# A change to a kernel

A Trainium2 kernel in raw Bass. Each change is traced through the code before it is run; then its result is given, and at the end why.

## The inputs

From the reference program:

~~~python
kernel_name = 'mk_gnn_resnorm_d2_gnn_r32_1b0e1d'
~~~

The reference program's inputs, by name, type and shape:

~~~text
x: float32 [3125, 128]
src: int32 [53125]
dst: int32 [53125]
edge_type_3: int32 [53125]
edge_weight: float32 [53125]
L0_gnn_W_self1: float32 [128, 150]
L0_gnn_W_neigh1: float32 [128, 150]
L0_gnn_b1: float32 [150]
L0_gnn_W_self2: float32 [150, 128]
L0_gnn_W_neigh2: float32 [150, 128]
L0_gnn_b2: float32 [128]
L1_gnn_W: float32 [3, 128, 128]
L1_gnn_gamma: float32 [128]
L1_gnn_beta: float32 [128]
L1_gnn_running_mean: float32 [128]
L1_gnn_running_var: float32 [128]
~~~

## The kernel

This version passes the check below. Parts that the changes do not touch are left out, as marked.

~~~python
from contextlib import ExitStack
import numpy as np
import concourse.bass as bass
from concourse import mybir
F32 = mybir.dt.float32
F16 = mybir.dt.float16
BF16 = mybir.dt.bfloat16
I32 = mybir.dt.int32
ALU = mybir.AluOpType
ACT = mybir.ActivationFunctionType
AX = mybir.AxisListType
P = 125
SLOTS = 5
BANK = 512
ROUND = 12582912.0
J = 18
PLACES = 128
JP = J + J % 2
ROWS = 128
WINDOW_SHARES = (9, 18)
SIGNS = 12
DEPTH = 4
TYPE_STEP = 128
WEIGHT_SCALE = 64.0
BUILD_BANKS = 3
LAG = 2
RANKS = 128
X_LIMIT, WEIGHT_LIMIT, BIAS_LIMIT, EDGE_LIMIT = 32.0, 0.2, 16.0, 500.0
LOW = 2048.0
def gnn_block(nc, x, edges, ew, w_self1, w_neigh1, b1, w_self2, w_neigh2, b2,
              w_rel, gamma, beta, run_mean, run_var, out):
    E = edges.shape[1]
    src, dst, etype = (edges[k, 0:E] for k in range(3))
    N, F = x.shape
    H = w_self1.shape[1]
    R = w_rel.shape[0]
    LISTS = edges.shape[0]
    GATHERED, HIGH, LOWER, FULL, DENSE = (k * BANK for k in (3, 4, 5, 6, 7))
    TILES, CHUNKS = N // P, E // P
    H2 = H - F
    TRIPS = CHUNKS // SLOTS
    DTRIPS = TILES // SLOTS
    ACC = TILES * F
    BANKS = -(-ACC // BANK)
    WINDOW = ROWS * J
    COLS = TILES * J
    KEYS = TILES + 1
    BUCKETS = KEYS * TILES
    HALF = BUCKETS // 2
    RING = KEYS // 2
    PAIRS = TILES // 2
    XW = 2 * F + 2
    FIELDS = 4
    SLOT_WORDS = TILES * FIELDS * KEYS // 2
    SPLIT = (14, KEYS - 14)
    GROUPS = -(-TILES // 4)
    assert N == TILES * P and E == CHUNKS * P and TRIPS * SLOTS == CHUNKS and DTRIPS * SLOTS == TILES
    assert H * WEIGHT_LIMIT * (2 * F * X_LIMIT * WEIGHT_LIMIT + BIAS_LIMIT) < 65504
    assert KEYS * J <= BANK and HALF <= BANK and KEYS % 2 == 0
    with ExitStack() as ctx:
        def sb(name, shape, dt=F32):
            return ctx.enter_context(nc.sbuf_tensor(name, shape, dt))
        def sem(name):
            return ctx.enter_context(nc.semaphore(name))
        def sems(name, n=SLOTS):
            return [sem(f"{name}{k}") for k in range(n)]
# ... lines 67 to 71 left out
                def cut(shape, dt=F32):
                    n = 1
                    for d in shape[1:]:
                        n *= d
                    words = -(-n * mybir.dt.size(dt) // 4)
                    assert at[0] + words <= size // 4, (name, shape)
                    ap = whole[0:shape[0], at[0]:at[0] + words]
                    at[0] += words
                    if dt != F32:
                        ap = ap.bitcast(dt)
                    ap = ap[:, 0:n]
                    if len(shape) == 3:
                        ap = ap.rearrange("p (a b) -> p a b", b=shape[2])
                    if len(shape) == 4:
                        ap = ap.rearrange("p (a b c) -> p a b c", b=shape[2], c=shape[3])
                    return ap
                return cut
            return cutter
        g_table = nc.dram_tensor("g_table", (N, F), F32).ap()
        y_table = nc.dram_tensor("y_table", (R * N, F), F32).ap()
        rows_dram = nc.dram_tensor("rows_dram", (ROWS, COLS), I32).ap()
        slots_dram = nc.dram_tensor("slots_dram", (RANKS, SLOT_WORDS), F32).ap()
        scales_dram = nc.dram_tensor("scales_dram", (ROWS, 2 * COLS), F32).ap()
        ps = ctx.enter_context(nc.psum_tensor("ps", [128, 8 * BANK], F32))
        acc = ps
        DEG = BANKS * BANK
        x_sb = sb("x_sb", [P, TILES, F])
# ... lines 99 to 118 left out
        pairs = region("pairs", 2 * PLACES * KEYS * 2)
        slots = region("slots", 11264)
        adj = big()([P, TILES, TILES * P], BF16)
        xhl = features()([P, TILES, XW], F16)
        ghl = pairs()([P, TILES, 2 * F], F16)
        cut = big()
# ... lines 125 to 129 left out
        tile_limits = cut([P, SIGNS])
        win = cut([ROWS, LISTS, COLS], I32)
        win_w = cut([ROWS, TILES, J])
        bucket = cut([ROWS, KEYS, COLS], F16)
        before = cut([ROWS, KEYS, COLS], F16)
        bucket_of = cut([ROWS, COLS + 1], F16)[:, 0:COLS]
        rank_iota = cut([ROWS, RANKS, JP], F16)
        rank_hot = cut([ROWS, SLOTS, RANKS * JP], F16)
        rank = cut([ROWS, TILES, JP], F16)
        values = cut([ROWS, FIELDS, COLS], F16)
        record = cut([ROWS, SLOTS, FIELDS * KEYS * JP], F16)
        lower = cut([ROWS, ROWS], F16)
        ident_h = cut([ROWS, ROWS], F16)
        ones_h = cut([ROWS, ROWS], F16)
# ... lines 144 to 148 left out
        src_n, dst_n, src_hi, src_lo, dst_hi, dst_lo, tile_of, is_in, is_self, typ_n, is_r1 = (
            cut([ROWS, COLS]) for _ in range(11))
        rel_row = cut([ROWS, COLS], I32)
        cut = pairs()
        both_hot = [cut([RANKS, 2, PLACES * w], BF16) for w in SPLIT]
        cut = slots()
# ... lines 155 to 157 left out
        x_low = pairs()([P, TILES * F])
        is_out = pairs()([128, TILES * F])
        cut = slots()
# ... lines 161 to 166 left out
        cut = features()
# ... lines 168 to 170 left out
        cut = big()
# ... lines 172 to 176 left out
        FREED = -(-(TILES * F + 3 * COLS + SLOT_WORDS + 4 * F) * 4 // (N * 2))
# ... lines 178 to 194 left out
        cut = big()
# ... lines 196 to 204 left out
        cut = slots()
# ... lines 206 to 208 left out
        cut = features()
        g_g_sb = cut([P, TILES, F])
        cut = pairs()
# ... lines 212 to 220 left out
        cut = big(2 * TILES * F + 12 * CHUNKS + N + P + SLOTS * (1 + F))
# ... lines 222 to 225 left out
        DST_IN, X_IN, W_IN, WINW_IN = (sem(n) for n in ("DST_IN", "X_IN", "W_IN", "WINW_IN"))
        WIN_IN = sems("WIN_IN", 3)
        consts = sem("consts")
        ident_made = sem("ident_made")
        dve_step = sem("dve_step")
# ... lines 231 to 235 left out
        buckets_marked = sem("buckets_marked")
# ... lines 237 to 241 left out
        ranks_parts = sem("ranks_parts")
# ... lines 243 to 252 left out
        high_ready = sem("high_ready")
        pairs_ready = sem("pairs_ready")
# ... lines 255 to 343 left out
        def bank(k, a=0, b=BANK):
            return ps[:, k * BANK + a:k * BANK + b]
        def nth(trip, k):
            return trip * SLOTS + (k + 1 - SLOTS)
        def one(t):
            return bass.ds(t, 1)
        def conv_bank(k, a=0, b=BANK):
            return bank(k + 1, a, b)
        def pipeline(eng, step, peeled=1):
            def trip(i, first=False, last=False):
                for k in range(SLOTS + (DEPTH if last else 0)):
                    back = lambda d, k=k: (i * SLOTS + (k - d), (k - d) % SLOTS, i + (k - d) // SLOTS)
                    has = lambda d, k=k: (not first or k - d >= 0) and (not last or k - d < SLOTS)
                    step(back, has)
            trip(0, first=True)
            for i in range(1, peeled):
                trip(i)
            with eng.Fori(peeled, DTRIPS - 1) as i:
                trip(i)
            trip(DTRIPS - 1, last=True)
        def previous_use(b, ring):
            return b - ring + 1 if b >= ring else max(c for c in range(KEYS) if c % ring == b) - KEYS + 1
        def window_loads(eng, queue, first, end):
            eng.wait_ge(starts_ready, 1)
            def window(t, start):
                eng.dma_start(win[:, :, bass.ds(t * J, J)],
                              edges[:, bass.ds(start, WINDOW)].rearrange("a (p j) -> p a j", j=J)).then_inc(WIN_IN[queue], 16)
            at = lambda t: eng.value_load(start_i[0:1, one(t)], min_val=0, max_val=E - WINDOW)
            triples = (end - first) // 3
            with eng.Fori(0, triples) as i:
                for t, start in [(i * 3 + (first + n), at(i * 3 + (first + n))) for n in range(3)]:
                    window(t, start)
            for t in range(first + 3 * triples, end):
                window(t, at(t))
        @block.sync
        def _(sp):
# ... lines 380 to 393 left out
            with sp.If(fits):
# ... lines 395 to 402 left out
                def store_rows(i):
                    for k in range(SLOTS):
                        sp.wait_ge(y_kept, nth(i + 2, k))
                        sp.dma_start(
                            y_table.rearrange("(r n) f -> n r f", r=R)[bass.ds((i * SLOTS + k) * P, P), :, :],
                            y_slot[:, k, :].rearrange("p (r f) -> p r f", r=R)).then_inc(y_stored[k], 16)
# ... lines 409 to 421 left out
                with sp.Fori(0, PAIRS) as q:
                    sp.wait_ge(out_ready, q * 2 + 2)
                    sp.dma_start(nodes[:, bass.ds(q * 2, 2), :], result[:, bass.ds(q * 2, 2), :]).then_inc(out_stored[0], 16)
                sp.wait_ge(out_ready, TILES)
                sp.dma_start(nodes[:, TILES - 1, :], result[:, TILES - 1, :]).then_inc(out_stored[0], 16)
                sp.wait_ge(out_stored[0], 16 * (PAIRS + 1))
            with sp.Else():
# ... lines 429 to 448 left out
                sp.wait_ge(any_normed, 2)
                sp.dma_start(out.rearrange("(t p) f -> p t f", p=P), x_sb[:]).then_inc(any_out_stored, 16)
                sp.wait_ge(any_out_stored, 16)
        @block.gpsimd
        def _(pool):
            def iota(out_ap, pattern, base=0):
                return nc.gpsimd.iota(out_ap, pattern=pattern, base=base, channel_multiplier=0,
                                      allow_small_or_imprecise_dtypes=True)
            iota(tile_limits, [[-P, SIGNS]]).then_inc(limits_made, 1)
            pool.wait_ge(limits_made, 1)
            nc.gpsimd.tensor_scalar(tile_limits, tile_limits, 0.5, None, ALU.add).then_inc(limits_made, 1)
            nc.gpsimd.memset(eps[:], 1e-5)
            nc.gpsimd.memset(ones_f, 1.0)
# ... lines 462 to 466 left out
            nc.gpsimd.memset(xhl[:, :, 2 * F:XW], 1.0)
            nc.gpsimd.memset(ident[:], 0.0).then_inc(consts, 1)
            iota(tile_of.rearrange("p (t j) -> p t j", j=J), [[1, TILES], [0, J]]).then_inc(consts, 1)
            pool.wait_ge(consts, 2)
            nc.gpsimd.affine_select(out=ident[:], in_=ident[:], compare_op=ALU.not_equal, fill=1.0, base=0,
                                    pattern=[[-1, 128]], channel_multiplier=1)
            nc.gpsimd.affine_select(out=ident_h, in_=ident_h, compare_op=ALU.not_equal, fill=1.0, base=0,
                                    pattern=[[-1, ROWS]], channel_multiplier=1)
            nc.gpsimd.affine_select(out=lower, in_=lower, compare_op=ALU.is_gt, fill=0.0, base=0,
                                    pattern=[[1, ROWS]], channel_multiplier=-1).then_inc(ident_made, 1)
            window_loads(pool, 2, WINDOW_SHARES[1], TILES)
            with pool.Fori(0, TILES) as t:
                start = pool.value_load(start_i[0:1, one(t)], min_val=0, max_val=E - WINDOW)
                pool.dma_start(win_w[:, one(t), :].rearrange("p a j -> p (a j)"),
                               ew[bass.ds(start, WINDOW)].rearrange("(p j) -> p j", j=J)).then_inc(WINW_IN, 16)
            iota(rank_iota, [[1, RANKS], [0, JP]]).then_inc(ident_made, 1)
            iota(place_iota[:], [[1, PLACES], [0, 2]], base=1).then_inc(ident_made, 1)
            pool.wait_ge(flag_ready, 1)
            fits = pool.value_load(flag_i[0:1, 0:1], min_val=0, max_val=1)
            with pool.If(fits):
                pool.wait_ge(sums2_ready, nth(DTRIPS, SLOTS - 1))
                iota(place_f, [[1, P]], base=1).then_inc(place_made, 1)
                for k in range(SLOTS):
                    pool.wait_ge(y_stored[k], 16 * DTRIPS)
                def gather(q, u, fresh):
                    pool.wait_ge(idx_ready, q + 1)
                    if not fresh:
                        pool.wait_ge(tile_done, q - 1)
                    pool.sem_inc(issued, 1)
                    for j in range(J):
                        pool.indirect_dma_start(
                            out=feat_t[:, u, j * F:(j + 1) * F], out_offset=None, in_=y_table,
                            in_offset=bass.IndirectOffsetOnAxis(ap=idx_t[:, u, j:j + 1], axis=0)).then_inc(landed[u], 16)
                for q in range(2):
                    gather(q, q, True)
# ... lines 502 to 505 left out
            with pool.Else():
# ... lines 507 to 509 left out
                for layer, table in enumerate((x, g_table, y_table)):
                    if layer == 1:
                        for k in range(SLOTS):
                            pool.wait_ge(any_g_stored[k], 16 * DTRIPS)
                    if layer == 2:
                        for k in range(SLOTS):
                            pool.wait_ge(any_y_stored[k], 16 * DTRIPS)
                    with pool.Fori(layer * TRIPS, (layer + 1) * TRIPS) as i:
                        for k in range(SLOTS):
                            pool.wait_ge(any_idx_ready, nth(i + 1, k))
                            pool.wait_ge(any_chunk_done, nth(i + 1, k))
                            pool.sem_inc(any_issued, 1)
                            pool.indirect_dma_start(
                                out=g_feat[:, k, :], out_offset=None, in_=table,
                                in_offset=bass.IndirectOffsetOnAxis(ap=g_idx[:, k:k + 1], axis=0)).then_inc(any_landed[k], 16)
        @block.scalar
        def _(act):
# ... lines 527 to 529 left out
                nc.scalar.activation(signs, dst_all, ACT.Sign, bias=tile_limits[:, t:t + 1],
                                     accum_out=sign_sums[:, t:t + 1]).then_inc(signs_summed, 1)
                act.wait_ge(signs_summed, t)
            act.wait_ge(X_IN, 16)
            act.wait_ge(consts, 1)
            nc.scalar.activation(xhl[:, :, 0:F], x_sb[:], ACT.Copy).then_inc(high_ready, 1)
            window_loads(act, 1, WINDOW_SHARES[0], WINDOW_SHARES[1])
            act.wait_ge(flag_ready, 1)
            fits = act.value_load(flag_i[0:1, 0:1], min_val=0, max_val=1)
            with act.If(fits):
# ... lines 540 to 545 left out
                with act.Fori(0, DTRIPS) as i:
                    for k in range(SLOTS):
                        act.wait_ge(sorted_out, nth(i + 2, k))
                        copy(buckets[:, one(i * SLOTS + k), :],
                             ps[:, k * BANK:k * BANK + FIELDS * KEYS].rearrange("p (a f) -> p a f", a=1)).then_inc(sorted_kept, 1)
                act.wait_ge(rows_saved, 48)
                with act.Fori(0, TILES) as t:
# ... lines 553 to 561 left out
                def first_conv(back, has):
                    if has(0):
                        t, k, _ = back(0)
                        act.wait_ge(g_ready, t + 1)
                        copy(row_x[0:P, k, :], x_sb[:, one(t), :].rearrange("p a f -> p (a f)")).then_inc(row_ready, 1)
                    if has(1):
                        t, k, _ = back(1)
# ... lines 569 to 605 left out
                def feed(q, u, fresh):
                    if not fresh:
                        act.wait_ge(tile_done, q - 1)
                    copy(idx_t[:, u, :], rows_in[:, bass.ds(q * (2 * J), J)]).then_inc(idx_ready, 1)
# ... lines 610 to 613 left out
                def copy_sums(q, fresh):
                    act.wait_ge(block_used, q * KEYS + KEYS)
                    if not fresh:
                        act.wait_ge(dense_done, q)
                    copy(sum_high, ps[:, HIGH:HIGH + 2 * P])
                    nc.scalar.activation(dense_sums[:, 2, :], ps[:, FULL:FULL + P], ACT.Copy,
                                         scale=1.0 / WEIGHT_SCALE).then_inc(sums_copied, 1)
                def roots(q):
                    act.wait_ge(var3_ready, q * 2 + 2)
                    nc.scalar.activation(rstd[:, 0:2], mv[:, 0:2, 1], ACT.Sqrt, bias=eps[0:P, :]).then_inc(root3_ready, 1)
# ... lines 624 to 647 left out
            with act.Else():
                def feed(layer, rows):
                    with act.Fori(0, TRIPS) as i:
                        for k in range(SLOTS):
                            act.wait_ge(any_chunk_done, nth(i + 1 + TRIPS * layer, k))
                            nc.scalar.copy(g_idx[:, k:k + 1], rows[:, bass.ds(i * SLOTS + k, 1)]).then_inc(any_idx_ready, 1)
# ... lines 654 to 658 left out
                nc.scalar.copy(g_wrT[:].rearrange("p r f -> p (r f)"), acc[:, DEG:DEG + R * F]).then_inc(any_wr_kept, 1)
                act.wait_ge(X_IN, 16)
                act.wait_ge(W_IN, 16 * 9)
                act.wait_ge(any_mean_ready, 1)
                with act.Fori(0, DTRIPS) as i:
                    for k in range(SLOTS):
                        act.wait_ge(any_turned, nth(i + 1, k))
                        nc.scalar.copy(g_row_x[:, k, :], x_sb[:, bass.ds(i * SLOTS + k, 1), :])
                        nc.scalar.copy(g_row_m[:, k, :], g_mean_sb[:, bass.ds(i * SLOTS + k, 1), :]).then_inc(any_rows_ready, 1)
                    for k in range(SLOTS):
                        act.wait_ge(any_turned, nth(i + 2, k))
# ... lines 670 to 681 left out
                with act.Fori(0, DTRIPS) as i:
                    for k in range(SLOTS):
                        act.wait_ge(any_turned1, nth(i + 1, k))
                        nc.scalar.copy(g_row_x[:, k, :], x_sb[:, bass.ds(i * SLOTS + k, 1), :]).then_inc(any_rows1_ready, 1)
                    for k in range(SLOTS):
                        act.wait_ge(any_turned1, nth(i + 2, k))
# ... lines 688 to 696 left out
        def _(dve):
            V = nc.vector
            steps = [0]
            def step(instruction):
                steps[0] += 1
                instruction.then_inc(dve_step, 1)
                dve.wait_ge(dve_step, steps[0])
# ... lines 704 to 709 left out
            step(V.tensor_scalar(before_lim[:, 1:SIGNS], sign_sums[:, 1:SIGNS], -0.5, CHUNKS / 2, ALU.mult, ALU.add))
            V.memset(rank, 0.0).then_inc(starts_counted, 1)
            dve.wait_ge(starts_summed, 1)
            V.tensor_scalar(start_i[:], ps[0:1, 7 * BANK:7 * BANK + TILES], float(E - WINDOW), None,
                            ALU.min).then_inc(starts_ready, 1)
            dve.wait_ge(high_ready, 1)
            xl = x_low.rearrange("p (t f) -> p t f", f=F)
            step(V.tensor_tensor(xl, x_sb[:], xhl[:, :, 0:F], ALU.subtract))
            V.tensor_scalar(xhl[:, :, F:2 * F], xl, LOW, None, ALU.mult).then_inc(pairs_ready, 1)
            def count_outside(c, checks, limit):
                n, width = checks.shape
                step(V.tensor_scalar(is_out[0:n, 0:width], checks, limit, None, ALU.is_gt, ALU.add,
                                     accum_out=outside[0:n, 2 * c:2 * c + 1]))
                step(V.tensor_scalar(is_out[0:n, 0:width], checks, -limit, None, ALU.is_lt, ALU.add,
                                     accum_out=outside[0:n, 2 * c + 1:2 * c + 2]))
            dve.wait_ge(pairs_ready, 1)
            step(V.memset(outside, 0.0))
            count_outside(0, x_sb[:].rearrange("p t f -> p (t f)"), X_LIMIT)
            for queue, tiles in enumerate(np.diff((0, *WINDOW_SHARES, TILES)).tolist()):
                dve.wait_ge(WIN_IN[queue], 16 * tiles)
            dve.wait_ge(consts, 2)
            V.tensor_copy(src_n, win[:, 0, :])
            V.tensor_copy(typ_n, win[:, 2, :])
            step(V.tensor_copy(dst_lo, win[:, 1, :]))
# ... lines 734 to 745 left out
            step(V.tensor_tensor(dst_n, dst_n, is_self, ALU.mult))
            step(V.tensor_tensor(dst_n, dst_n, src_hi, ALU.add))
            step(V.scalar_tensor_tensor(out=bucket_of, in0=dst_n, scalar=1.0, in1=is_in, op0=ALU.add, op1=ALU.mult))
            for b in range(KEYS):
                mark = V.tensor_scalar(bucket[:, b, :], bucket_of, float(b + 1), None, ALU.is_equal)
            mark.then_inc(buckets_marked, 1)
            dve.wait_ge(W_IN, 16 * 9)
            checked = ((w1s[:], WEIGHT_LIMIT), (w1n[:], WEIGHT_LIMIT),
                       (w2[:], WEIGHT_LIMIT), (w2t[:], WEIGHT_LIMIT), (b1a[:], BIAS_LIMIT), (b1b[:], BIAS_LIMIT))
            for c, (checks, limit) in enumerate(checked):
                count_outside(c + 1, checks, limit)
            marks = bucket.rearrange("p b (t j) -> p (b t) j", j=J)
            ahead = before.rearrange("p b (t j) -> p (b t) j", j=J)
            dve.wait_ge(prefixes_counted, 1)
            for h in range(2):
                step(V.tensor_copy(ahead[:, h * HALF:(h + 1) * HALF, 0:1],
                                   ps[0:ROWS, (2 + h) * BANK:(2 + h) * BANK + HALF].rearrange("p (c a) -> p c a", a=1)))
            for j in range(1, J):
                step(V.tensor_tensor(ahead[:, :, j], ahead[:, :, j - 1], marks[:, :, j - 1], ALU.add))
            V.tensor_tensor(before, before, bucket, ALU.mult).then_inc(ranks_parts, 1)
            dve.wait_ge(WINW_IN, 16 * TILES)
            count_outside(len(checked) + 1, win_w.rearrange("p t j -> p (t j)"), EDGE_LIMIT)
            V.tensor_copy(outside_h, outside).then_inc(limits_checked, 1)
# ... lines 769 to 772 left out
            step(V.tensor_scalar(src_n, win_w.rearrange("p t j -> p (t j)"), 1.0, 0.5, ALU.add, ALU.mult))
            V.tensor_tensor(src_n, src_n, is_r1, ALU.mult).then_inc(dve_step, 1)
            steps[0] += 1
            step(V.tensor_scalar(is_r1, is_r1, -1.0, 1.0, ALU.mult, ALU.add))
            V.tensor_tensor(src_n, src_n, is_r1, ALU.add).then_inc(numbers_ready, 1)
            dve.wait_ge(numbers_ready, 1)
            V.tensor_scalar(values[:, 0, :], src_lo, 1.0, None, ALU.add)
            V.scalar_tensor_tensor(out=values[:, 1, :], in0=typ_n, scalar=float(TYPE_STEP), in1=dst_lo,
                                   op0=ALU.mult, op1=ALU.add)
            step(V.tensor_scalar(values[:, 2, :], src_n, WEIGHT_SCALE, None, ALU.mult))
            step(V.scalar_tensor_tensor(out=values[:, 3, :], in0=src_n, scalar=WEIGHT_SCALE, in1=values[:, 2, :],
                                        op0=ALU.mult, op1=ALU.subtract))
            dve.wait_ge(buckets_counted, 1)
            step(V.tensor_copy(flag_row, ps[0:1, 0:2 * BANK].rearrange("p (b c) -> p b c", b=2)[:, :, 0:HALF]))
            dve.wait_ge(limits_summed, 1)
# ... lines 788 to 797 left out
            with dve.If(fits):
                for k in range(SLOTS):
                    dve.sem_inc(bank_free, 1)
                dve.wait_ge(ranks_summed, 1)
                step(V.tensor_copy(rank[:, :, 0:J], ps[0:ROWS, 7 * BANK:7 * BANK + COLS].rearrange("p (t j) -> p t j", j=J)))
                dve.wait_ge(ident_made, 2)
                with dve.Fori(0, DTRIPS) as i:
                    for k in range(SLOTS):
                        dve.wait_ge(sorted_out, nth(i + 1, k))
                        V.tensor_tensor(rank_hot[:, k, :].rearrange("p (r j) -> p r j", j=JP), rank_iota,
                                        rank[:, one(i * SLOTS + k), :].broadcast_to([ROWS, RANKS, JP]),
                                        ALU.is_equal)
                        here = bass.ds((i * SLOTS + k) * J, J)
                        V.tensor_tensor(
                            record[:, k, :].rearrange("p (f b j) -> p f b j", b=KEYS, j=JP)[:, :, :, 0:J],
                            bucket[:, :, here].rearrange("p (a b) j -> p a b j", a=1).broadcast_to([ROWS, FIELDS, KEYS, J]),
                            values[:, :, here].rearrange("p f (a j) -> p f a j", a=1).broadcast_to([ROWS, FIELDS, KEYS, J]),
                            ALU.mult).then_inc(rank_hot_ready, 1)
                dve.wait_ge(ident_made, 3)
                dve.wait_ge(pairs_ready, 1)
                dve.wait_ge(sorted_kept, nth(DTRIPS + 1, SLOTS - 1))
                def every_place(groups):
                    return place_iota[:].rearrange("p n (g c) -> p g n c", g=1).broadcast_to([RANKS, groups, PLACES, 2])
                def by_place(field, groups):
                    return field.rearrange("p a (g c) -> p g a c", c=2).broadcast_to([RANKS, groups, PLACES, 2])
                def tile_hot(t, h, f):
                    w, at = SPLIT[h], f * KEYS + h * SPLIT[0]
                    return V.tensor_tensor(
                        both_hot[h][:, f, :].rearrange("p (g n c) -> p g n c", n=PLACES, c=2), every_place(w // 2),
                        by_place(buckets[:, one(t), at:at + w], w // 2), ALU.is_equal)
# ... lines 828 to 841 left out
                def mean(t, k):
# ... lines 843 to 851 left out
                    V.tensor_scalar(low[:, k % 2, :], conv_bank(k, F, 2 * F)[0:P, :], rstd[:, k:k + 1],
                                    1.0 / LOW, ALU.mult, ALU.mult).then_inc(conv_step, 1)
                    dve.wait_ge(conv_step, s + 3)
                    V.scalar_tensor_tensor(out=low[:, k % 2, :], in0=conv_bank(k, 0, F)[0:P, :],
# ... lines 856 to 877 left out
                def first_conv(back, has):
                    if has(1):
                        mean(*back(1)[0:2])
                    if has(4):
                        self_part(*back(4)[0:2])
# ... lines 883 to 944 left out
                def destinations(q, u, fresh=False):
                    if not fresh:
                        dve.wait_ge(tile_done, q - 1)
                    for j in range(J):
                        c = q * (2 * J) + j
                        made = V.tensor_scalar(dst_t[:, u, j * P:(j + 1) * P], place_f, scales_in[:, one(c)],
                                               scales_in[:, one(c + COLS)], ALU.is_equal, ALU.mult)
                    made.then_inc(dst_ready, 1)
# ... lines 953 to 961 left out
                def join_sums(q):
                    dve.wait_ge(sums_copied, q + 1)
                    V.scalar_tensor_tensor(out=dense_sums[:, 0:2, :].rearrange("p a n -> p (a n)"),
                                           in0=ps[:, LOWER:LOWER + 2 * P],
                                           scalar=1.0 / LOW, in1=sum_high, op0=ALU.mult, op1=ALU.add).then_inc(sums_joined, 1)
# ... lines 967 to 986 left out
                def norm_out(q, kinds=(0, 1)):
                    dve.wait_ge(root3_ready, q + 1)
                    V.reciprocal(rstd[:, kinds[0]:2], rstd[:, kinds[0]:2]).then_inc(root_inv3, 1)
                    dve.wait_ge(root_inv3, q + 1)
                    for kind in kinds:
                        V.tensor_scalar(result[:, one(q * 2 + (1 - kind)), :].rearrange("p a f -> p (a f)"), z_t[:, kind, :],
                                        mv[:, kind, 0:1], rstd[:, kind:kind + 1],
                                        ALU.subtract, ALU.mult).then_inc(out_ready, 1)
                def pair(q, u, last=False):
                    join_sums(q - 1)
                    norm_in(q - 1, 1)
                    one_hots(q, 1)
                    norm_in(q - 1, 0)
                    destinations(q, u, isinstance(q, int) and q < 2)
                    norm_out(q - 1)
                    if not last:
                        one_hots(q + 1, 0)
# ... lines 1004 to 1019 left out
            with dve.Else():
                dve.wait_ge(WINW_IN, 16 * TILES)
                steps = [0]
                def step(instruction):
                    steps[0] += 1
                    instruction.then_inc(any_dve_step, 1)
                    dve.wait_ge(any_dve_step, steps[0])
# ... lines 1027 to 1061 left out
                def onehots(layer):
                    with dve.Fori(0, TRIPS) as i:
                        for k in range(SLOTS):
                            c = bass.ds(i * SLOTS + k, 1)
                            dve.wait_ge(any_chunk_done, nth(i + 1 + TRIPS * layer, k))
                            if layer == 2:
                                V.tensor_scalar(g_onehot[:, k, :], g_node_iota[:], g_dst_f[:, c], g_scale[:, c], ALU.is_equal,
                                                ALU.mult).then_inc(any_onehot_ready, 1)
                            else:
                                V.tensor_scalar(g_onehot[:, k, :], g_node_iota[:], g_dst_f[:, c], None,
                                                ALU.is_equal).then_inc(any_onehot_ready, 1)
                def summed(layer):
                    dve.wait_ge(any_chunk_done, nth(TRIPS * (layer + 1) + 1, SLOTS - 1))
                sums = acc[0:P, 0:ACC].rearrange("p (t f) -> p t f", f=F)
                inv_bc = deg_inv[:].rearrange("p (t a) -> p t a", a=1).broadcast_to([P, TILES, F])
                def layer_norm(rows, n):
                    with dve.Fori(0, TILES) as t:
                        V.bn_stats(g_stats[:, bass.ds(t, 1), :], rows[:, bass.ds(t, 1), :]).then_inc(any_stats_made, 1)
                    dve.wait_ge(any_stats_made, n * TILES)
                    for t in range(TILES):
# ... lines 1082 to 1086 left out
                    r = g_rstd[:].rearrange("p (t a) -> p t a", a=1).broadcast_to([P, TILES, F])
                    V.tensor_tensor(x_sb[:], rows[:], r, ALU.mult).then_inc(any_normed, 1)
                    dve.wait_ge(any_normed, n)
                onehots(0)
                summed(0)
                V.tensor_tensor(g_mean_sb[:], sums, inv_bc, ALU.mult).then_inc(any_mean_ready, 1)
                dve.wait_ge(X_IN, 16)
                dve.wait_ge(W_IN, 16 * 9)
                b2_bc = b2r[:].rearrange("p (a f) -> p a f", a=1).broadcast_to([P, TILES, F])
# ... lines 1096 to 1111 left out
                step(V.tensor_tensor(g_bn_b[:], g_bn_a[:], g_bn[:, 2, :], ALU.mult))
                V.tensor_tensor(g_bn_b[:], g_bn[:, 1, :], g_bn_b[:], ALU.subtract).then_inc(any_x1_ready, 1)
                dve.wait_ge(any_x1_ready, 1)
                for k in range(SLOTS):
# ... lines 1116 to 1126 left out
        def _(pe):
            mm = nc.tensor.matmul
            pe.wait_ge(starts_counted, 1)
            pe.wait_ge(consts, 1)
            mm(ps[0:1, 7 * BANK:7 * BANK + TILES], ones_f, before_lim, start=True, stop=True).then_inc(starts_summed, 1)
            pe.wait_ge(buckets_marked, 1)
            pe.wait_ge(ident_made, 1)
            marks = bucket.rearrange("p b (t j) -> p (b t) j", j=J)
            for h in range(2):
                for j in range(J):
                    last = mm(ps[0:ROWS, (2 + h) * BANK:(2 + h) * BANK + HALF], lower, marks[:, h * HALF:(h + 1) * HALF, j],
                              start=(j == 0), stop=(j == J - 1))
            last.then_inc(prefixes_counted, 1)
            for h in range(2):
                for j in range(J):
                    last = mm(ps[0:1, h * BANK:h * BANK + HALF], ones_h[:, 0:1], marks[:, h * HALF:(h + 1) * HALF, j],
                              start=(j == 0), stop=(j == J - 1))
            last.then_inc(buckets_counted, 1)
            pe.wait_ge(ranks_parts, 1)
            for b in range(KEYS):
                last = mm(ps[0:ROWS, 7 * BANK:7 * BANK + COLS], ident_h, before[:, b, :], start=(b == 0), stop=(b == KEYS - 1))
            last.then_inc(ranks_summed, 1)
            pe.wait_ge(limits_checked, 1)
            mm(ps[0:1, 4 * BANK:4 * BANK + 16], ones_all, outside_h, start=True, stop=True).then_inc(limits_summed, 1)
            pe.wait_ge(flag_ready, 1)
            fits = pe.value_load(flag_i[0:1, 0:1], min_val=0, max_val=1)
            with pe.If(fits):
# ... lines 1154 to 1158 left out
                with pe.Fori(0, DTRIPS) as i:
                    for k in range(SLOTS):
                        pe.wait_ge(rank_hot_ready, nth(i + 1, k))
                        pe.wait_ge(sorted_kept, nth(i + 1, k))
                        hot = rank_hot[:, k, :].rearrange("p (r j) -> p r j", j=JP)
                        fields = record[:, k, :].rearrange("p (g j) -> p g j", j=JP)
                        for j in range(J):
                            last = mm(bank(k, 0, FIELDS * KEYS), hot[:, :, j], fields[:, :, j],
                                      start=(j == 0), stop=(j == J - 1))
                        last.then_inc(sorted_out, 1)
                pe.wait_ge(sorted_kept, nth(DTRIPS + 1, SLOTS - 1))
# ... lines 1170 to 1191 left out
                def first_conv(back, has):
# ... lines 1193 to 1215 left out
                    if has(3):
# ... lines 1217 to 1220 left out
                        mm(g, row_x[0:H2, k, 0:P], w2t[:], start=False, stop=True).then_inc(g_ready, 1)
                pe.wait_ge(pairs_ready, 1)
                pe.wait_ge(W_IN, 16 * 9)
                pipeline(pe, first_conv)
# ... lines 1225 to 1250 left out
                def dense_out(q):
                    pe.wait_ge(sums_joined, q + 1)
                    pe.wait_ge(sums_copied, q + 1)
                    if not isinstance(q, int) or q > 0:
                        pe.wait_ge(dense_read, q)
                    for n, r in enumerate((0, 2, 1)):
                        last = mm(ps[0:P, DENSE:DENSE + F], dense_sums[:, n, :], wrT[:, r * F:(r + 1) * F],
                                  start=(n == 0), stop=(n == 2))
                    last.then_inc(dense_done, 1)
# ... lines 1260 to 1285 left out
                def dense(q, u, first=False):
                    for b in range(KEYS + LAG):
                        if b < KEYS:
                            build(q, b, first)
                        if b == LAG and not first:
                            pe.wait_ge(sums_joined, q)
                            pe.wait_ge(sums_copied, q)
                        if b >= LAG:
                            use(q, b - LAG, u)
                        if b == 8 and not first:
                            dense_out(q - 1)
                def gathered(q, u, i, first=False):
                    pe.wait_ge(dst_ready, q + 1)
                    if not first:
                        pe.wait_ge(acc_read, q)
                    pe.wait_ge(landed[u], (i + 1) * (16 * J))
                    for j in range(J):
                        last = mm(ps[0:P, GATHERED:GATHERED + F], dst_t[:, u, j * P:(j + 1) * P],
                                  feat_t[:, u, j * F:(j + 1) * F], start=(j == 0), stop=(j == J - 1))
                    last.then_inc(tile_done, 1)
# ... lines 1306 to 1318 left out
                def clear(b, width=BANK):
                    mm(acc[0:P, b * BANK:b * BANK + width], g_zeros[:], g_node_iota[:, 0:width], start=True, stop=False,
                       skip_group_check=True)
# ... lines 1322 to 1333 left out
                def aggregate(layer):
                    for b in range(BANKS):
                        clear(b)
                    with pe.Fori(layer * TRIPS, (layer + 1) * TRIPS) as i:
                        for k in range(SLOTS):
                            pe.wait_ge(any_landed[k], 16 * i + 16)
                            pe.wait_ge(any_onehot_ready, nth(i + 1, k))
                            for t in range(TILES):
                                last = mm(acc[0:P, t * F:(t + 1) * F], g_onehot[:, k, t * P:(t + 1) * P], g_feat[:, k, :],
                                          start=False, stop=False, skip_group_check=True)
                            last.then_inc(any_chunk_done, 1)
# ... lines 1345 to 1386 left out
_INS = ["x", "edges", "edge_weight", "L0_gnn_W_self1", "L0_gnn_W_neigh1", "L0_gnn_b1",
        "L0_gnn_W_self2", "L0_gnn_W_neigh2", "L0_gnn_b2", "L1_gnn_W", "L1_gnn_gamma", "L1_gnn_beta",
        "L1_gnn_running_mean", "L1_gnn_running_var"]
def kernel(**inputs):
# ... lines 1391 to 1397 left out
    for name in _INS:
        a = np.ascontiguousarray(inputs[name])
        arrays[f"in_{name}"] = a
        args.append(nc.dram_tensor(f"in_{name}", a.shape, mybir.dt.from_np(a.dtype), kind="ExternalInput").ap())
    out = nc.dram_tensor("out", arrays["in_x"].shape, F32, kind="ExternalOutput").ap()
# ... lines 1403 to 1406 left out
~~~

## The check

Each version is built for the chip and then run in the instruction-level simulator with its race detector on. The run must end, and the outputs must be finite and agree with the reference within bounds. A version can fail by a data race, a semaphore race, a deadlock, NaN or inf, wrong values, a read of memory that it has not written, or a refusal by the build. The simulator fills memory that was never written with NaN and refuses most reads of bytes that still belong to an earlier tile.

## Change 1, to the kernel above

~~~diff
--- before.py
+++ after.py
@@ -14,8 +14,8 @@
 BANK = 512
 ROUND = 12582912.0
 J = 18
+JP = J // 2
 PLACES = 128
-JP = J + J % 2
 ROWS = 128
 WINDOW_SHARES = (9, 18)
 SIGNS = 12
@@ -56,7 +56,7 @@
     GROUPS = -(-TILES // 4)
     assert N == TILES * P and E == CHUNKS * P and TRIPS * SLOTS == CHUNKS and DTRIPS * SLOTS == TILES
     assert H * WEIGHT_LIMIT * (2 * F * X_LIMIT * WEIGHT_LIMIT + BIAS_LIMIT) < 65504
-    assert KEYS * J <= BANK and HALF <= BANK and KEYS % 2 == 0
+    assert COLS <= BANK and HALF <= BANK and KEYS % 2 == 0 and J % 2 == 0
     with ExitStack() as ctx:
         def sb(name, shape, dt=F32):
             return ctx.enter_context(nc.sbuf_tensor(name, shape, dt))
@@ -130,14 +130,17 @@
         tile_limits = cut([P, SIGNS])
         win = cut([ROWS, LISTS, COLS], I32)
         win_w = cut([ROWS, TILES, J])
-        bucket = cut([ROWS, KEYS, COLS], F16)
-        before = cut([ROWS, KEYS, COLS], F16)
-        bucket_of = cut([ROWS, COLS + 1], F16)[:, 0:COLS]
-        rank_iota = cut([ROWS, RANKS, JP], F16)
-        rank_hot = cut([ROWS, SLOTS, RANKS * JP], F16)
-        rank = cut([ROWS, TILES, JP], F16)
-        values = cut([ROWS, FIELDS, COLS], F16)
-        record = cut([ROWS, SLOTS, FIELDS * KEYS * JP], F16)
+        marks = cut([ROWS, J, KEYS * TILES], F16)
+        ahead = cut([ROWS, J, KEYS * TILES], F16)
+        marks_by_tile = cut([ROWS, TILES * JP, KEYS * 2], F16)
+        bucket_of = cut([ROWS, COLS], F16)
+        bucket_by_j = cut([ROWS, J, TILES], F16)
+        rank_iota = cut([ROWS, RANKS, 2], F16)
+        key_iota = cut([ROWS, KEYS, 2], F16)
+        rank_hot = marks.rearrange("p j b -> p (j b)")[:, 0:SLOTS * JP * RANKS * 2].rearrange("p (k g) -> p k g", k=SLOTS)
+        rank = cut([ROWS, TILES, J], F16)
+        values = cut([ROWS, TILES * JP, FIELDS, 2], F16)
+        record = ahead.rearrange("p j b -> p (j b)")[:, 0:SLOTS * JP * FIELDS * KEYS * 2].rearrange("p (k g) -> p k g", k=SLOTS)
         lower = cut([ROWS, ROWS], F16)
         ident_h = cut([ROWS, ROWS], F16)
         ones_h = cut([ROWS, ROWS], F16)
@@ -467,7 +470,8 @@
             nc.gpsimd.memset(xhl[:, :, 2 * F:XW], 1.0)
             nc.gpsimd.memset(ident[:], 0.0).then_inc(consts, 1)
             iota(tile_of.rearrange("p (t j) -> p t j", j=J), [[1, TILES], [0, J]]).then_inc(consts, 1)
-            pool.wait_ge(consts, 2)
+            iota(key_iota, [[1, KEYS], [0, 2]], base=1).then_inc(consts, 1)
+            pool.wait_ge(consts, 3)
             nc.gpsimd.affine_select(out=ident[:], in_=ident[:], compare_op=ALU.not_equal, fill=1.0, base=0,
                                     pattern=[[-1, 128]], channel_multiplier=1)
             nc.gpsimd.affine_select(out=ident_h, in_=ident_h, compare_op=ALU.not_equal, fill=1.0, base=0,
@@ -479,7 +483,7 @@
                 start = pool.value_load(start_i[0:1, one(t)], min_val=0, max_val=E - WINDOW)
                 pool.dma_start(win_w[:, one(t), :].rearrange("p a j -> p (a j)"),
                                ew[bass.ds(start, WINDOW)].rearrange("(p j) -> p j", j=J)).then_inc(WINW_IN, 16)
-            iota(rank_iota, [[1, RANKS], [0, JP]]).then_inc(ident_made, 1)
+            iota(rank_iota, [[1, RANKS], [0, 2]]).then_inc(ident_made, 1)
             iota(place_iota[:], [[1, PLACES], [0, 2]], base=1).then_inc(ident_made, 1)
             pool.wait_ge(flag_ready, 1)
             fits = pool.value_load(flag_i[0:1, 0:1], min_val=0, max_val=1)
@@ -530,10 +534,10 @@
                 nc.scalar.activation(signs, dst_all, ACT.Sign, bias=tile_limits[:, t:t + 1],
                                      accum_out=sign_sums[:, t:t + 1]).then_inc(signs_summed, 1)
                 act.wait_ge(signs_summed, t)
+            window_loads(act, 1, WINDOW_SHARES[0], WINDOW_SHARES[1])
             act.wait_ge(X_IN, 16)
             act.wait_ge(consts, 1)
             nc.scalar.activation(xhl[:, :, 0:F], x_sb[:], ACT.Copy).then_inc(high_ready, 1)
-            window_loads(act, 1, WINDOW_SHARES[0], WINDOW_SHARES[1])
             act.wait_ge(flag_ready, 1)
             fits = act.value_load(flag_i[0:1, 0:1], min_val=0, max_val=1)
             with act.If(fits):
@@ -712,22 +716,18 @@
             dve.wait_ge(starts_summed, 1)
             V.tensor_scalar(start_i[:], ps[0:1, 7 * BANK:7 * BANK + TILES], float(E - WINDOW), None,
                             ALU.min).then_inc(starts_ready, 1)
-            dve.wait_ge(high_ready, 1)
-            xl = x_low.rearrange("p (t f) -> p t f", f=F)
-            step(V.tensor_tensor(xl, x_sb[:], xhl[:, :, 0:F], ALU.subtract))
-            V.tensor_scalar(xhl[:, :, F:2 * F], xl, LOW, None, ALU.mult).then_inc(pairs_ready, 1)
             def count_outside(c, checks, limit):
                 n, width = checks.shape
                 step(V.tensor_scalar(is_out[0:n, 0:width], checks, limit, None, ALU.is_gt, ALU.add,
                                      accum_out=outside[0:n, 2 * c:2 * c + 1]))
                 step(V.tensor_scalar(is_out[0:n, 0:width], checks, -limit, None, ALU.is_lt, ALU.add,
                                      accum_out=outside[0:n, 2 * c + 1:2 * c + 2]))
-            dve.wait_ge(pairs_ready, 1)
+            dve.wait_ge(X_IN, 16)
             step(V.memset(outside, 0.0))
             count_outside(0, x_sb[:].rearrange("p t f -> p (t f)"), X_LIMIT)
             for queue, tiles in enumerate(np.diff((0, *WINDOW_SHARES, TILES)).tolist()):
                 dve.wait_ge(WIN_IN[queue], 16 * tiles)
-            dve.wait_ge(consts, 2)
+            dve.wait_ge(consts, 3)
             V.tensor_copy(src_n, win[:, 0, :])
             V.tensor_copy(typ_n, win[:, 2, :])
             step(V.tensor_copy(dst_lo, win[:, 1, :]))
@@ -746,23 +746,31 @@
             step(V.tensor_tensor(dst_n, dst_n, is_self, ALU.mult))
             step(V.tensor_tensor(dst_n, dst_n, src_hi, ALU.add))
             step(V.scalar_tensor_tensor(out=bucket_of, in0=dst_n, scalar=1.0, in1=is_in, op0=ALU.add, op1=ALU.mult))
+            step(V.tensor_copy(bucket_by_j, bucket_of.rearrange("p (t j) -> p j t", j=J)))
             for b in range(KEYS):
-                mark = V.tensor_scalar(bucket[:, b, :], bucket_of, float(b + 1), None, ALU.is_equal)
+                mark = V.tensor_scalar(marks[:, :, b * TILES:(b + 1) * TILES], bucket_by_j, float(b + 1), None, ALU.is_equal)
             mark.then_inc(buckets_marked, 1)
+            V.tensor_tensor(
+                marks_by_tile.rearrange("p r (b c) -> p r b c", c=2),
+                bucket_of.rearrange("p (r b c) -> p r b c", b=1, c=2).broadcast_to([ROWS, TILES * JP, KEYS, 2]),
+                key_iota.rearrange("p b (r c) -> p r b c", r=1).broadcast_to([ROWS, TILES * JP, KEYS, 2]),
+                ALU.is_equal)
             dve.wait_ge(W_IN, 16 * 9)
             checked = ((w1s[:], WEIGHT_LIMIT), (w1n[:], WEIGHT_LIMIT),
                        (w2[:], WEIGHT_LIMIT), (w2t[:], WEIGHT_LIMIT), (b1a[:], BIAS_LIMIT), (b1b[:], BIAS_LIMIT))
             for c, (checks, limit) in enumerate(checked):
                 count_outside(c + 1, checks, limit)
-            marks = bucket.rearrange("p b (t j) -> p (b t) j", j=J)
-            ahead = before.rearrange("p b (t j) -> p (b t) j", j=J)
+            dve.wait_ge(buckets_marked, 1)
             dve.wait_ge(prefixes_counted, 1)
             for h in range(2):
-                step(V.tensor_copy(ahead[:, h * HALF:(h + 1) * HALF, 0:1],
-                                   ps[0:ROWS, (2 + h) * BANK:(2 + h) * BANK + HALF].rearrange("p (c a) -> p c a", a=1)))
+                step(V.tensor_copy(ahead[:, 0, h * HALF:(h + 1) * HALF], ps[0:ROWS, (2 + h) * BANK:(2 + h) * BANK + HALF]))
             for j in range(1, J):
-                step(V.tensor_tensor(ahead[:, :, j], ahead[:, :, j - 1], marks[:, :, j - 1], ALU.add))
-            V.tensor_tensor(before, before, bucket, ALU.mult).then_inc(ranks_parts, 1)
+                step(V.tensor_tensor(ahead[:, j, :], ahead[:, j - 1, :], marks[:, j - 1, :], ALU.add))
+            V.tensor_tensor(ahead, ahead, marks, ALU.mult).then_inc(ranks_parts, 1)
+            dve.wait_ge(high_ready, 1)
+            xl = x_low.rearrange("p (t f) -> p t f", f=F)
+            step(V.tensor_tensor(xl, x_sb[:], xhl[:, :, 0:F], ALU.subtract))
+            V.tensor_scalar(xhl[:, :, F:2 * F], xl, LOW, None, ALU.mult).then_inc(pairs_ready, 1)
             dve.wait_ge(WINW_IN, 16 * TILES)
             count_outside(len(checked) + 1, win_w.rearrange("p t j -> p (t j)"), EDGE_LIMIT)
             V.tensor_copy(outside_h, outside).then_inc(limits_checked, 1)
@@ -776,12 +784,13 @@
             step(V.tensor_scalar(is_r1, is_r1, -1.0, 1.0, ALU.mult, ALU.add))
             V.tensor_tensor(src_n, src_n, is_r1, ALU.add).then_inc(numbers_ready, 1)
             dve.wait_ge(numbers_ready, 1)
-            V.tensor_scalar(values[:, 0, :], src_lo, 1.0, None, ALU.add)
-            V.scalar_tensor_tensor(out=values[:, 1, :], in0=typ_n, scalar=float(TYPE_STEP), in1=dst_lo,
+            by_two = lambda v: v.rearrange("p (r c) -> p r c", c=2)
+            V.tensor_scalar(values[:, :, 0, :], by_two(src_lo), 1.0, None, ALU.add)
+            V.scalar_tensor_tensor(out=values[:, :, 1, :], in0=by_two(typ_n), scalar=float(TYPE_STEP), in1=by_two(dst_lo),
                                    op0=ALU.mult, op1=ALU.add)
-            step(V.tensor_scalar(values[:, 2, :], src_n, WEIGHT_SCALE, None, ALU.mult))
-            step(V.scalar_tensor_tensor(out=values[:, 3, :], in0=src_n, scalar=WEIGHT_SCALE, in1=values[:, 2, :],
-                                        op0=ALU.mult, op1=ALU.subtract))
+            step(V.tensor_scalar(values[:, :, 2, :], by_two(src_n), WEIGHT_SCALE, None, ALU.mult))
+            step(V.scalar_tensor_tensor(out=values[:, :, 3, :], in0=by_two(src_n), scalar=WEIGHT_SCALE,
+                                        in1=values[:, :, 2, :], op0=ALU.mult, op1=ALU.subtract))
             dve.wait_ge(buckets_counted, 1)
             step(V.tensor_copy(flag_row, ps[0:1, 0:2 * BANK].rearrange("p (b c) -> p b c", b=2)[:, :, 0:HALF]))
             dve.wait_ge(limits_summed, 1)
@@ -799,19 +808,25 @@
                 for k in range(SLOTS):
                     dve.sem_inc(bank_free, 1)
                 dve.wait_ge(ranks_summed, 1)
-                step(V.tensor_copy(rank[:, :, 0:J], ps[0:ROWS, 7 * BANK:7 * BANK + COLS].rearrange("p (t j) -> p t j", j=J)))
+                step(V.tensor_copy(rank, ps[0:ROWS, 7 * BANK:7 * BANK + COLS].rearrange("p (j t) -> p t j", j=J)))
                 dve.wait_ge(ident_made, 2)
                 with dve.Fori(0, DTRIPS) as i:
                     for k in range(SLOTS):
                         dve.wait_ge(sorted_out, nth(i + 1, k))
-                        V.tensor_tensor(rank_hot[:, k, :].rearrange("p (r j) -> p r j", j=JP), rank_iota,
-                                        rank[:, one(i * SLOTS + k), :].broadcast_to([ROWS, RANKS, JP]),
-                                        ALU.is_equal)
-                        here = bass.ds((i * SLOTS + k) * J, J)
+                        t = i * SLOTS + k
                         V.tensor_tensor(
-                            record[:, k, :].rearrange("p (f b j) -> p f b j", b=KEYS, j=JP)[:, :, :, 0:J],
-                            bucket[:, :, here].rearrange("p (a b) j -> p a b j", a=1).broadcast_to([ROWS, FIELDS, KEYS, J]),
-                            values[:, :, here].rearrange("p f (a j) -> p f a j", a=1).broadcast_to([ROWS, FIELDS, KEYS, J]),
+                            rank_hot[:, k, :].rearrange("p (a r c) -> p a r c", r=RANKS, c=2),
+                            rank_iota.rearrange("p r (a c) -> p a r c", a=1).broadcast_to([ROWS, JP, RANKS, 2]),
+                            rank[:, one(t), :].rearrange("p r (a c) -> p a r c", c=2).broadcast_to([ROWS, JP, RANKS, 2]),
+                            ALU.is_equal)
+                        here = bass.ds(t * JP, JP)
+                        V.tensor_tensor(
+                            record[:, k, :].rearrange("p (a f g) -> p a f g", a=JP, f=FIELDS).rearrange(
+                                "p a f (b c) -> p (a f) b c", c=2),
+                            marks_by_tile[:, here, :].rearrange("p a (f b c) -> p a f b c", f=1, c=2).broadcast_to(
+                                [ROWS, JP, FIELDS, KEYS, 2]),
+                            values[:, here, :, :].rearrange("p a f (b c) -> p a f b c", b=1).broadcast_to(
+                                [ROWS, JP, FIELDS, KEYS, 2]),
                             ALU.mult).then_inc(rank_hot_ready, 1)
                 dve.wait_ge(ident_made, 3)
                 dve.wait_ge(pairs_ready, 1)
@@ -1131,20 +1146,19 @@
             mm(ps[0:1, 7 * BANK:7 * BANK + TILES], ones_f, before_lim, start=True, stop=True).then_inc(starts_summed, 1)
             pe.wait_ge(buckets_marked, 1)
             pe.wait_ge(ident_made, 1)
-            marks = bucket.rearrange("p b (t j) -> p (b t) j", j=J)
             for h in range(2):
                 for j in range(J):
-                    last = mm(ps[0:ROWS, (2 + h) * BANK:(2 + h) * BANK + HALF], lower, marks[:, h * HALF:(h + 1) * HALF, j],
+                    last = mm(ps[0:ROWS, (2 + h) * BANK:(2 + h) * BANK + HALF], lower, marks[:, j, h * HALF:(h + 1) * HALF],
                               start=(j == 0), stop=(j == J - 1))
             last.then_inc(prefixes_counted, 1)
             for h in range(2):
                 for j in range(J):
-                    last = mm(ps[0:1, h * BANK:h * BANK + HALF], ones_h[:, 0:1], marks[:, h * HALF:(h + 1) * HALF, j],
+                    last = mm(ps[0:1, h * BANK:h * BANK + HALF], ones_h[:, 0:1], marks[:, j, h * HALF:(h + 1) * HALF],
                               start=(j == 0), stop=(j == J - 1))
             last.then_inc(buckets_counted, 1)
             pe.wait_ge(ranks_parts, 1)
             for b in range(KEYS):
-                last = mm(ps[0:ROWS, 7 * BANK:7 * BANK + COLS], ident_h, before[:, b, :], start=(b == 0), stop=(b == KEYS - 1))
+                last = mm(ps[0:ROWS, 7 * BANK:7 * BANK + COLS], ident_h, ahead[:, :, b * TILES:(b + 1) * TILES], start=(b == 0), stop=(b == KEYS - 1))
             last.then_inc(ranks_summed, 1)
             pe.wait_ge(limits_checked, 1)
             mm(ps[0:1, 4 * BANK:4 * BANK + 16], ones_all, outside_h, start=True, stop=True).then_inc(limits_summed, 1)
@@ -1160,10 +1174,10 @@
                     for k in range(SLOTS):
                         pe.wait_ge(rank_hot_ready, nth(i + 1, k))
                         pe.wait_ge(sorted_kept, nth(i + 1, k))
-                        hot = rank_hot[:, k, :].rearrange("p (r j) -> p r j", j=JP)
-                        fields = record[:, k, :].rearrange("p (g j) -> p g j", j=JP)
+                        hot = rank_hot[:, k, :].rearrange("p (a r c) -> p a r c", r=RANKS, c=2)
+                        fields = record[:, k, :].rearrange("p (a g c) -> p a g c", a=JP, c=2)
                         for j in range(J):
-                            last = mm(bank(k, 0, FIELDS * KEYS), hot[:, :, j], fields[:, :, j],
+                            last = mm(bank(k, 0, FIELDS * KEYS), hot[:, j // 2, :, j % 2], fields[:, j // 2, :, j % 2],
                                       start=(j == 0), stop=(j == J - 1))
                         last.then_inc(sorted_out, 1)
                 pe.wait_ge(sorted_kept, nth(DTRIPS + 1, SLOTS - 1))
~~~

### Trace

1. Inventory of the diff.
 - `JP` 18 → 9; the asserts now name `COLS <= BANK` and `J % 2 == 0`.
 - Cuts in `big`: `marks`, `ahead`, `marks_by_tile`, `bucket_by_j` and `key_iota` are new. `rank_hot` aliases `marks`, `record` aliases `ahead`. `values`, `rank`, `rank_iota` and `bucket_of` are reshaped.
 - Pool: a third `consts` increment (`key_iota`), wait 3, shorter `rank_iota`.
 - ScalarE: `window_loads` moves ahead of the `xhl` activation.
 - VectorE: the `x_low`/`xhl` pair moves after `ranks_parts`; waits become `X_IN` 16 and `consts` 3.
 - VectorE: marks are j-major, plus a tile-major copy; new layouts for `values`, `rank`, `rank_hot` and `record`.
 - TensorE: operand slices follow these layouts.

2. Sizes. `SPLIT = (14, KEYS - 14)` and TILES an odd multiple of 5 with `KEYS * J <= BANK` give TILES=25, KEYS=26 (TILES=15 would leave a second share of 2 and make the shares 9, 18 exceed TILES). COLS=450 and HALF=325, so the asserts hold. The 18×25 ranks output is 450 columns, inside one 512-word bank.

3. Space in words. Old: 5850+5850+226+1152+5760+225+900+4680 = 24643. New: 5850×3+225+225+128+26+225+900 = 19279. The sequence shrinks. Do the aliases fit? `rank_hot` takes 5·9·128·2 = 11520 of the 18·650 = 11700 elements in `marks`. `record` takes 5·9·4·26·2 = 9360 of 11700. Both fit.

4. Does `rank_hot` overwrite `marks` while TensorE still reads it? TensorE reads `marks` for prefixes and counts, then waits `ranks_parts` and issues the matmuls ending in `ranks_summed`. MATMULs complete in program order, by the Trainium skill's TensorE page. VectorE runs `dve.wait_ge(ranks_summed, 1)` before the loop. The same increment ends the reads of `ahead`, hence covers `record`. VectorE's product over both buffers carries `ranks_parts`, which TensorE waited for. Closed for trip 0. On trips 1 and 4 the slot guard `sorted_out` is unchanged, and the slots in each alias are disjoint (2304 and 1872 elements).

5. Marks order. `bucket_by_j` is [j, t]; mark b writes `marks[:, j, b*25+t]`. Columns 0..324 and 325..649 are (b, t), the order the old `(b t)` view had, so banks 0 to 3 receive the same counts. For `ahead`, j=0 comes from PSUM, j=1 adds `marks[:, 0]`, j=17 adds `marks[:, 16]`, each with a `step`. `dve.wait_ge(buckets_marked, 1)` covers the VectorE read of marks. The final in-place product reads and writes identical positions.

6. Ranks. The moving operand `ahead[:, :, b*25:(b+1)*25]` streams (j, t), so output column is j*25+t. The copy reads `"p (j t) -> p t j"`. For t=24, j=17 it reads column 449 into the last rank. Correct, and `step` completes it.

7. One-hot of ranks. Output is (a, r, c). `rank_iota` gives r for each c; the broadcast rank gives rank[t, 2a+c]. TensorE takes `hot[:, j // 2, :, j % 2]`: j=0 → (0,0), j=9 → (4,1), j=17 → (8,1). All 18 are covered.

8. Record. `marks_by_tile[r, b, c]` compares bucket column 2r+c with b+1; r = t*9+a is column t*18+2a+c. `values[r, f, c]` uses the same column through `by_two`. At t=24 `here` is 216..224, inside 225. Output order is (a, f, b, c), and `fields` splits it into a, g=104, c. The g order (f, b) matches what the sorted banks held before.

9. Does the record instruction have legal operands? Output is written as [P,36,26,2], inputs as [P,9,4,26,2]. Counts are equal, 1872. In memory, input 0 is steps 52, 0, 1 with counts 9, 4, 52. Input 1 is 2, 0, 1 with counts 36, 26, 2, since steps 8 and 2 over 9 and 4 join. Output is one contiguous run. Each reduces to at most three free dims, as the skill's three 3-D patterns for this instruction ask. Does the differing rank stop the build? Printed ScalarE copies pair `[P, F]` with `[P, 1, F]`, but no printed VectorE line settles it. The Trainium skill does not say how the builder compares shapes. This remains a residual, not a finding. All operands are SBUF f16 starting at partition 0, so no differing quadrants arise.

10. First writes. `key_iota` is written by Pool with the third `consts` increment; VectorE waits 3 before use. Is `consts` ≥ 1 still the `ident` memset for ScalarE and TensorE? Pool issues it first, and the 3-wait on VectorE is the new total. `bucket_of` and `bucket_by_j` are each stepped. `marks_by_tile` has no increment of its own; the following `count_outside` steps drain later instructions on this strict FIFO engine long before the loop reads it. `rank_iota` is still covered by `ident_made` 2.

11. ScalarE move: can it deadlock? `window_loads` waits `starts_ready`, which VectorE increments after `starts_summed`, with no dependence on `high_ready`. VectorE then needs `WIN_IN[1]`, issued by ScalarE before the activation. `high_ready` needs only `X_IN` and `consts` after that. VectorE meets `high_ready` after `ranks_parts`. No cycle.

12. `x_low` and `is_out` share `pairs`. Now `is_out` is used first. Does `x_low` disturb a pending check? Every `count_outside` instruction is stepped, so no. After `xhl[:, :, F:2F]` is issued, the EDGE check writes `is_out` over `xl`, which that instruction reads, and the old `wait_ge(pairs_ready, 1)` no longer stands between. Is this a race? Both are on VectorE, in strict FIFO order; the skill says the next operation does not start until the pipe empties, and warns only about reading after writing. The printed code also issues `src_n * is_r1` then overwrites `is_r1` without a wait between. Only write-after-read is present. Closed.

13. Removed ordering through `high_ready`. `is_out` may now be written before the activation. ScalarE's activation touches only `x_sb` and `xhl`. Its Sign passes feed `sign_sums`, which VectorE consumes before `starts_ready` (the wait itself is left out). The first check reads `x_sb` after `X_IN`. TensorE reads `xhl` after `pairs_ready`, which follows VectorE's `high_ready` wait and its `consts` wait.

14. Does full-width `x_low`, now written after `src_n` and its neighbours, land on them? They are cut after `cut = big()`, with some lines between left out. They cannot start at the front of `pairs`, since the EDGE check wrote 450 words there while they lived. Nor can they share `xhl`, which had to survive them. Nothing printed places them under `x_low`.

15. `values` rows: row 2 is stepped before row 3 reads it; row 3 is stepped. `flag_row` is unchanged, since (b, t) order is kept.

16. Weighing. No ordering fault or wrong index was found. The riskiest new access is `rank_hot` over `marks`, closed by `dve.wait_ge(ranks_summed, 1)`. The remaining doubts are the rank difference in the record operands and unseen region placements. The forecast is a pass.

Verdict before the run: it passes the check (chance of passing: 78 in 100).

### Result

The version failed with a data race.

~~~text
RaceCondition: Single-core race (core 0)
WRITE(pairs) without proper synchronization with prior op READ(pairs) which is DVE instruction #102, but this WRITE is only synchronized with DVE instructions through #101.
Prior Instruction I-3273 : DVE TensorScalarPtr wait:S[dve_step]>=67 out=[dt.float16@features_set+128:[[6450, 125], [258, 25], [1, 128]]] in=[dt.float32@pairs_set:[[3328, 125], [1, 3200]], 2048] op0=AluOpType.mult reverse0=False op1=AluOpType.bypass reverse1=False apply_transpose=False is_tensor_scalar_addr=False is_scalar_tensor_tensor=False is_tensor_tensor_scan=False negate_second_output=False  update:S[pairs_ready]++1
Current Instruction I-3275 : DVE TensorScalarPtr wait:S[WINW_IN]>=400 out=[dt.float32@pairs_set:[[3328, 128], [1, 450]], dt.float32@big_set+23719:[[39063, 128], [1, 1]]] in=[dt.float32@big_set+3124:[[39063, 128], [1, 450]], 500] op0=AluOpType.is_gt reverse0=False op1=AluOpType.add reverse1=False apply_transpose=False is_tensor_scalar_addr=False is_scalar_tensor_tensor=False is_tensor_tensor_scan=False negate_second_output=False  update:S[dve_step]++1
~~~

## Trying a fix

Step 12 names this pair and wrongly closes it. DVE #102 (I-3273) reads `x_low` in `pairs`, 3200 words, raising `pairs_ready`. I-3275 writes `is_out` over 450 of them, ordered only through #101, since the moved lines left `wait_ge(pairs_ready, 1)` behind. Completion needs a wait; queue order is insufficient.

~~~diff
--- before.py
+++ after.py
@@ -772,4 +772,5 @@
             step(V.tensor_tensor(xl, x_sb[:], xhl[:, :, 0:F], ALU.subtract))
             V.tensor_scalar(xhl[:, :, F:2 * F], xl, LOW, None, ALU.mult).then_inc(pairs_ready, 1)
+            dve.wait_ge(pairs_ready, 1)
             dve.wait_ge(WINW_IN, 16 * TILES)
             count_outside(len(checked) + 1, win_w.rearrange("p t j -> p (t j)"), EDGE_LIMIT)
~~~

The wait follows its only printed producer on the same engine, so `is_out` is written after the read of `x_low` completes, and no cycle arises. No semaphore count or space total changes. The other new reuses, `rank_hot` over `marks` and `record` over `ahead`, stand behind `ranks_summed`; `marks_by_tile` is covered by later steps. The remaining risk is a second fault after this point, likely only where left-out lines place the smaller `big` cuts. Chance of passing: 86 in 100.

The patched version passed the check.

The run confirms that completion order between the read of `x_low` and the write of `is_out` suffices for the check, though the patched version was not run on a chip. The patch cures the reported fault and keeps the rest of the change. The try says the moved lines "left `wait_ge(pairs_ready, 1)` behind", but the diff replaced it with `dve.wait_ge(X_IN, 16)`. The printed code shows no other place to mend.

## Why change 1 failed

The message reports that the Vector write of `is_out` was not synchronised with the earlier Vector read of `x_low` on the same bytes. Before the change `dve.wait_ge(pairs_ready, 1)` did this ahead of the first `is_out`. The `is_r1` pair passes unwaited, so not every such pair is refused. The runs do not show whether a chip would be harmed; the stale values measured on the skill's VectorE page come from reads after writes.

The trace in hindsight. Step 12 found the exact pair and closed it wrongly. It noted that the old `wait_ge(pairs_ready, 1)` "no longer stands between", then relied on strict FIFO and on the next operation not starting until the pipe empties. The same passage of the skill's VectorE page adds that a next operation that is not held starts earlier. Here both SBUF inputs and both outputs start at partition 0, so by that page's model the quadrants give no reason to hold it. Step 1's list of changed waits should have decided it: the replaced wait carried the order between `xl` and `is_out`.

Step 12 also leaned on `is_r1`, which is overwritten in place after an unwaited read. That pair reads and writes one tile with one extent, while here the extents differ. The message does not say why the checker accepts the former, so it was no licence. Step 16 then omitted the place. The patched version's pass shows that the rank difference left open in step 9 does not stop the build. The space sums of step 3 recount correctly.

To carry over. When a block is moved below a wait that followed it, list the shared buffers which that wait separated, and require, between a Vector read and a later Vector write of the same bytes, a wait for the completion of the read or of a later Vector instruction, or an explicit drain, since the race detector did not accept queue order for the `xl` and `is_out` pair, and its acceptance of the `is_r1` pair is unexplained.
